# A change to a kernel

A Trainium2 kernel in raw Bass. Each change is traced through the code before it is run; then its result is given, and at the end why.

## The inputs

From the reference program:

~~~python
kernel_name = 'mk_vit_tower_d2_tok_img1024_r4_329e6b'
~~~

The reference program's inputs, by name, type and shape:

~~~text
x: float32 [32, 3, 96, 96]
L0_tok_ln1_g: float32 [768]
L0_tok_ln1_b: float32 [768]
L0_tok_W_proj: float32 [768, 256]
L0_tok_b_proj: float32 [256]
L0_tok_ln2_g: float32 [256]
L0_tok_ln2_b: float32 [256]
L0_tok_cls_token: float32 [1, 1, 256]
L0_tok_pos_emb: float32 [1, 37, 256]
L0_attn_W_Q: float32 [256, 256]
L0_attn_W_K: float32 [256, 256]
L0_attn_W_V: float32 [256, 256]
L0_attn_W_O: float32 [256, 256]
L0_attn_q_ln_w: float32 [16]
L0_attn_q_ln_b: float32 [16]
L0_attn_k_ln_w: float32 [16]
L0_attn_k_ln_b: float32 [16]
L0_attn_sparse_W_V: float32 [16, 16, 128]
L0_attn_sparse_W_O: float32 [16, 128, 16]
L0_ffn_gate_w: float32 [256, 8]
L0_ffn_w1: float32 [8, 256, 1024]
L0_ffn_b1: float32 [8, 1024]
L0_ffn_w2: float32 [8, 1024, 256]
L0_ffn_b2: float32 [8, 256]
L1_attn_W_DQ: float32 [256, 32]
L1_attn_b_DQ: float32 [32]
L1_attn_W_UQ: float32 [32, 1024]
L1_attn_b_UQ: float32 [1024]
L1_attn_W_DKV: float32 [256, 32]
L1_attn_b_DKV: float32 [32]
L1_attn_W_UK: float32 [32, 1024]
L1_attn_b_UK: float32 [1024]
L1_attn_W_UV: float32 [32, 1024]
L1_attn_b_UV: float32 [1024]
L1_attn_W_QR: float32 [32, 256]
L1_attn_b_QR: float32 [256]
L1_attn_W_KR: float32 [256, 32]
L1_attn_b_KR: float32 [32]
L1_attn_W_O: float32 [1024, 256]
L1_attn_b_O: float32 [256]
L1_ffn_router_w: float32 [16, 256]
L1_ffn_gate_up_proj: float32 [16, 256, 512]
L1_ffn_down_proj: float32 [16, 256, 256]
L1_ffn_shared_gate_w: float32 [1024, 256]
L1_ffn_shared_up_w: float32 [1024, 256]
L1_ffn_shared_down_w: float32 [256, 1024]
~~~

## The kernel

This version passes the check below. Parts that the changes do not touch are left out, as marked.

~~~python
import concourse.bass as bass
from concourse import mybir
from contextlib import ExitStack
F32 = mybir.dt.float32
BF16 = mybir.dt.bfloat16
I32 = mybir.dt.int32
U32 = mybir.dt.uint32
ALU = mybir.AluOpType
ACT = mybir.ActivationFunctionType
AX = mybir.AxisListType
P = 128
B, C, HW, PS = 32, 3, 96, 16
G = HW // PS
ED = 256
KC = ED // P
PD = C * PS * PS
PC = PD // P
NP = G * G
S = NP + 1
TOK = B * S
NT = 10
QP = 64
PAIRS = B // 2
# ... lines 24 to 27 left out
H1, DK, DC = 8, 128, 32
E1, FF1, NT1, SF = 16, 256, 25, 1024
assert NT0 == (TOK + E0 * (P - 1)) // P and NT1 == (TOK + E1 * (P - 1)) // P
BLOCKS = [(0, 512), (512, 512), (1024, TOK - 1024)]
class Chain:
    def __init__(self, engine, sem, per=None):
        self.engine, self.sem, self.per, self.base, self.n = engine, sem, per, 0, 0
    def at(self, i):
        assert self.n in (0, self.per), (self.n, self.per)
        self.base, self.n = i * self.per, 0
    def did(self, ins):
        ins.then_inc(self.sem, 1)
        self.n += 1
    def wait(self):
        self.engine.wait_ge(self.sem, self.base + self.n)
def pipelined(engine, n, *stages):
    longest = max(delay for _, delay in stages)
    def step(at, r=None):
        for f, delay in stages:
            i = at - delay
            if r is not None:
                f(r * 2 + i, i % 2, r + i // 2)
            elif 0 <= i < n:
                f(i, i % 2, i // 2)
    first = (longest + 3) // 2
    for at in range(2 * first):
        step(at)
    with engine.Fori(first, n // 2) as r:
        step(0, r)
        step(1, r)
    for at in range(2 * (n // 2), n + longest):
        step(at)
def vit_tower(nc, a, out):
    ctx = ExitStack()
    with ctx:
        def sb(name, shape, dt=F32):
            return ctx.enter_context(nc.sbuf_tensor(name, shape, dt))[:]
# ... lines 65 to 70 left out
        shuffled = nc.dram_tensor("shuffled", (HD0, S * H0, B), F32, kind="Internal").ap()
        h = sb("h", [P, NT, ED])
        xn = sb("xn", [P, NT, ED])
        xT = sb("xT", [P, KC, NT * P])
# ... lines 75 to 78 left out
        ones_row = sb("ones_row", [1, P])
        before = sb("before", [P, P], BF16)
        ones16 = sb("ones16", [P, P], BF16)
        iota_e = sb("iota_e", [P, 17 * 2])
# ... lines 83 to 88 stand in the diff
        rstd = sb("rstd", [P, NT])
        logits = sb("logits", [P, NT, E1])
        top = sb("top", [P, NT])
# ... lines 92 to 114 left out
        k_w = sb("k_w", [P, 1])
        k_b = sb("k_b", [P, 1])
        k_of = sb("k_of", [P, 4])
        down_u = sb("down_u", [P, KC, P])
        down_k = sb("down_k", [P, KC, P])
        bias_u = sb("bias_u", [P, 1])
        bias_k = sb("bias_k", [P, 1])
        keyT = sb("keyT", [P, H1 // 2, P])
        valO = sb("valO", [P, 2, ED])
# ... lines 124 to 148 left out
        qT, kT, vT, woe = (wx.take(KC, ED) for _ in range(4))
        prep = Area(R2, R3)
        wq_raw, wk_raw, wv_raw, wo_raw = (prep.take(KC, ED) for _ in range(4))
        uk_raw, uq_raw, uv_raw = (prep.take(H1 * DK) for _ in range(3))
        qr_raw = prep.take(H1, P)
# ... lines 154 to 157 left out
        sq = squares.take(2 * KC * len(BLOCKS), 512)
        emb = Area(R3, RE)
        x_a = emb.take(C, PS, HW)
# ... lines 161 to 163 left out
        woT = emb.take(KC, ED)
        b_o = emb.take(ED)
        tiled_v, tiled_o, blockM = (emb.take(P) for _ in range(3))
        sv_w, so_w = emb.take(16), emb.take(16)
        emb1 = Area(R1, R2 - 8 * KB)
        x_b = emb1.take(C, PS, HW // 2)
        patch = emb1.take(2, PD)
        patchT = emb1.take(2, PC, P)
        w_proj = emb1.take(PC, ED)
        wg_proj = emb1.take(PC, ED)
        ln1_g, ln1_b = emb1.take(PC), emb1.take(PC)
        b_proj, bias_z, ln2_g, ln2_b = (emb1.take(ED) for _ in range(4))
        zero = emb1.take(8 * ED)
        at0 = Area(R3, RE)
        kn = at0.take(KC, B, S)
# ... lines 179 to 198 left out
        lat_k = at1.take(B * S)
        keys = at1.take(H1 // 2, B * S)
# ... lines 201 to 219 left out
        rows_in, rowsT, hid, hidT, rows_out = zip(experts0, experts1)
        psum = ctx.enter_context(nc.psum_tensor("psum", [P, 8 * 512], F32))
        def bank(b, n=1):
# ... lines 223 to 230 stand in the diff
        wp = a["L0_tok_W_proj"].rearrange("(f c) e -> c f e", c=C)
        loads["proj"] = [(w_proj[:, 2 * c:2 * c + 2, :], wp[c].rearrange("(k p) e -> p k e", p=P)) for c in range(C)] + [
            (v.rearrange("p (c k) -> p c k", c=C), a[name].rearrange("(k p c) -> p c k", p=P, c=C))
            for v, name in ((ln1_g, "L0_tok_ln1_g"), (ln1_b, "L0_tok_ln1_b"))] + [
            (b_proj[0:1, :], a["L0_tok_b_proj"].rearrange("(o e) -> o e", o=1)),
            (b_o[0:1, :], a["L1_attn_b_O"].rearrange("(o e) -> o e", o=1)),
            (ln2_g, a["L0_tok_ln2_g"].rearrange("(o e) -> o e", o=1).broadcast_to((P, ED))),
            (ln2_b, a["L0_tok_ln2_b"].rearrange("(o e) -> o e", o=1).broadcast_to((P, ED)))]
        pos = a["L0_tok_pos_emb"]
        def token_runs():
            for j in range(4):
                yield 0, G, j, 1 + G * j
            for j in range(4):
                yield G, G // 2, j, 1 + G * (4 + j % 2) + G // 2 * (j // 2)
        loads["pos"] = [(h[32 * j:32 * j + 32, t:t + nt, :], pos[:, n:n + nt, :].broadcast_to((32, nt, ED)))
                        for t, nt, j, n in token_runs()]
        cls_pos = xn[0:32, NT - 1, :]
        loads["cls"] = [(h[0:32, NT - 1, :], pos[0, 0:1, :].broadcast_to((32, ED))),
# ... lines 249 to 287 left out
        load_sem = {name: sem(f"ld_{name}") for name in loads}
        def arrived(engine, name, n=None):
            engine.wait_ge(load_sem[name], 16 * (len(loads[name]) if n is None else n))
# ... lines 291 to 324 left out
        def to_tiles(c):
            y = yT[:, c, :].rearrange("p (n b) -> p n b", b=B)
            o = ctxT[:, c, :].rearrange("p (n b) -> p n b", b=B)
            yield (o[:, 0:4 * G, :].rearrange("p (t j) b -> p t j b", j=4),
                   y[:, 1:1 + 4 * G, :].rearrange("p (j t) b -> p t j b", j=4))
            late_o = o[:, 4 * G:6 * G, :].rearrange("p (u w r) b -> p w u r b", w=2, r=2)
            late_y = y[:, 1 + 4 * G:1 + 6 * G, :].rearrange("p (r w u) b -> p w u r b", r=2, w=2)
            for w in range(2):
                yield late_o[:, w], late_y[:, w]
            yield o[:, S - 1, :], y[:, 0, :]
        gathered = [sem(f"gathered{t}") for t in range(NT)]
        silu1, mixed = sem("silu1"), sem("mixed")
# ... lines 337 to 343 stand in the diff
        def prep_done(n):
            return 1 + n + 1 - (n >= MIX)
        NCUT = 9
        def halves(n):
            return [(0, 5), (5, NT)] if n else [(0, G), (G, NT)]
# ... lines 349 to 351 left out
        @block.sync
        def _(sp):
            def load(name, part=slice(None)):
# ... lines 355 to 361 stand in the diff
            sp.wait_ge(prep_zeroed, 1)
            load("attn1")
            load("pos")
            load("cls")
            load("small")
            for l in range(2):
                zx = sorted_x[l].rearrange("(n p) e -> p n e", p=P)
                for n in range(0, nt_of[l], 8):
                    m = min(8, nt_of[l] - n)
                    sp.dma_start(zx[:, n:n + m, :], zero[:, 0:m * ED].rearrange("p (n e) -> p n e", e=ED))\
# ... lines 372 to 374 left out
            load("w1", slice(0, E0 - 1))
            sp.wait_ge(q_norm, len(QK) // 2)
            sp.wait_ge(k_norm, len(QK) // 2)
            load("w2", slice(0, E0 // 2))
            sp.wait_ge(c_taken, PAIRS)
            by_source = shuffled.rearrange("d (q h) b -> h d q b", h=H0)
            by_target = shuffled.rearrange("d (h q) b -> h d (q b)", h=H0)
            for hd in range(0, H0, HEADS):
                c, r = hd // 8, HD0 * (hd % 8)
                sp.dma_start(by_source[hd:hd + HEADS],
                             ctxT[r:r + HEADS * HD0, c, :].rearrange("p (q b) -> p q b", b=B)).then_inc(spread, 16)
# ... lines 386 to 403 left out
            load("shared")
            load("gate_up")
            sp.wait_ge(w_mm, 12)
            load("down")
# ... lines 408 to 418 left out
        @block.gpsimd
        def _(pool):
            ch = Chain(pool, sem("pool_chain"))
# ... lines 422 to 435 stand in the diff
                ch.wait()
            ch.did(pool.memset(ident[:], 0.0))
            ch.did(pool.memset(block16[:], 1.0))
# ... lines 439 to 441 left out
            ch.did(pool.memset(eps_col[:], EPS))
            ch.wait()
            select(ident[:], [[-1, P]], ALU.not_equal, 1.0, 0, 1)
# ... lines 445 to 448 left out
            ch.did(pool.iota(iota_e[:], pattern=[[1, 34]], base=0, channel_multiplier=0,
                             allow_small_or_imprecise_dtypes=True))
            ch.did(pool.iota(thresholds[:], pattern=[[P, NT]], base=0, channel_multiplier=0,
# ... lines 452 to 457 stand in the diff
            pool.tensor_tensor(out=hp, in0=hp, in1=ln2_b.rearrange("p (o e) -> p o e", o=1)
                               .broadcast_to((P, NCUT, ED)), op=ALU.add).then_inc(pos_ready, 1)
            arrived(pool, "cls")
            pool.tensor_tensor(out=h[0:32, NT - 1, :], in0=h[0:32, NT - 1, :], in1=cls_pos, op=ALU.add)\
                .then_inc(pos_ready, 1)
            pool.wait_ge(embedded, 1)
            pool.wait_ge(prep_out, prep_done(len(PREP) - 1))
            for v in (q_ring, xv, v_ring, p_ring):
                last = pool.memset(v, 0.0)
# ... lines 467 to 480 stand in the diff
                for k in range(KC):
                    ins = pool.tensor_copy(xv[:, s, k, :].rearrange("p (j n) -> p j n", j=2)[:, :, 0:S],
# ... lines 483 to 488 stand in the diff
                        in0=kn[:, c, bass.ds(i * 2, 2), :].rearrange("p j (o n) -> p j o n", o=1)
                        .broadcast_to((P, 2, 4, S)),
                        in1=k_of[:].rearrange("p (o h q) -> p o h q", o=1, q=1).broadcast_to((P, 2, 4, S)),
                        op=ALU.mult).then_inc(k_ready, 1)
            def back(i, s, k):
                pool.wait_ge(p_sum, i + 1)
                pv = p_ring[:, s, :, 0:S]
                pool.tensor_tensor(out=pv, in0=pv, in1=sm[:, s, :].rearrange("p (g o) -> p g o", o=1)
                                   .broadcast_to((P, 16, S)), op=ALU.mult).then_inc(p_norm, 1)
            pipelined(pool, PAIRS, (front, 0), (back, 1))
            def scatter(l):
                pool.wait_ge(slots_ready, l + 1)
                pool.wait_ge(zero_stored, 16 * 7)
                for t in range(NT):
                    n = P if t < NT - 1 else B
# ... lines 504 to 532 left out
            pool.wait_ge(lat_ready, 6)
            pool.sem_inc(p1_norm, 1)
            def front1(i, s, k):
                pool.wait_ge(lv_mm, i)
                pool.wait_ge(p1_norm, i)
                pool.tensor_copy(lk_ring[:, s, :].rearrange("p (j n) -> p j n", j=2)[:, :, 0:S],
                                 lat_k.rearrange("p (b n) -> p b n", n=S)[:, bass.ds(i * 2, 2), :])\
                    .then_inc(lk_ready, 1)
            def back1(i, s, k):
# ... lines 542 to 544 left out
                pool.tensor_tensor(out=pv, in0=pv, in1=sm1[:, s, :].rearrange("p (g o) -> p g o", o=1)
                                   .broadcast_to((P, 8, S)), op=ALU.mult).then_inc(p1_norm, 1)
            pipelined(pool, PAIRS, (front1, 0), (back1, 1))
            scatter(1)
            store_rows(1)
            gather(1)
        @block.scalar
        def _(act):
# ... lines 553 to 560 stand in the diff
                   .then_inc(ln1_sd, 1)
            def prep_out_of_psum(n):
                what = PREP[n]
                if what == "mix":
                    return
                act.wait_ge(prep_mm, n + 2)
                src = bank(7 - n % 2)
                two = lambda v: v.rearrange("p k e -> p (k e)")
                if what in ("q", "k", "v", "woT", "woe"):
                    dst = {"q": qT, "k": kT, "v": vT, "woT": woT, "woe": woe}[what]
                    evacuated(prep_out, two(dst), src)
                elif what == "router":
                    evacuated(prep_out, two(routerT1[:]), src[:, 0:KC * E1])
                elif what == "b1":
                    evacuated(prep_out, two(b1T[:]), src[:, 0:E0 * FF0 // P])
                elif what in ("uk0", "uk1"):
                    m = 4 * (what == "uk1")
                    evacuated(prep_out, two(ukT[:, m:m + 4, :]), src)
                elif what in ("uq", "uv"):
                    evacuated(prep_out, two(uqT if what == "uq" else uvT), src[:, 0:H1 * (DC + 1)])
                elif what == "keyT":
                    evacuated(prep_out, keyT[:].rearrange("p a (r n) -> p (a r) n", r=2)[:, :, 0:DC + 1],
                              src[:, 0:H1 * (DC + 1)].rearrange("p (g n) -> p g n", g=H1))
                elif what == "valO":
                    evacuated(prep_out, two(valO[:]), src)
                elif what == "bias_o":
                    evacuated(prep_out, bias_o[:], src[:, 0:ED])
            def ln2_deviation(n, t0, t1):
                act.wait_ge(ln2_stats, n + 1)
                act.activation(sd[:, t0:t1], meanvar[:, t0:t1, 1], ACT.Sqrt, bias=eps_col[:, 0:1])\
                   .then_inc(ln2_sd, 1)
            ln1_deviation(0, 0, G)
            for t in range(NCUT):
                act.wait_ge(patch_mm, t + 1)
                if t >= 2:
# ... lines 596 to 604 stand in the diff
                        prep_out_of_psum(n)
            ln2_deviation(1, G, NCUT)
            def deviation(n, half):
                t0, t1 = halves(n)[half]
                act.wait_ge(ln_stats, 2 * n + half + 1)
                act.activation(sd[:, t0:t1], meanvar[:, t0:t1, 1], ACT.Sqrt, bias=eps_col[:, 0:1])\
                   .then_inc(ln_sd, 1)
            def layernorm(n):
                for half, (t0, t1) in enumerate(halves(n)):
                    if n or half:
                        deviation(n, half)
                    for t in range(t0, t1):
                        act.wait_ge(xT_mm, NT * n + t + 1)
                        act.activation(xT[:, :, P * t:P * t + P],
                                       bank(t % 3)[:, 0:KC * P].rearrange("p (k n) -> p k n", k=KC),
                                       ACT.Copy).then_inc(xT_ready, 1)
            deviation(0, 0)
            for n in range(2 * (NCUT - PREP_AT), len(PREP)):
                prep_out_of_psum(n)
            layernorm(0)
            for b, (v0, v1) in enumerate(QK_BATCHES + [(len(QK), len(QK))]):
                for v in range(v0, v1):
                    n = BLOCKS[QK[v][2]][1]
                    act.wait_ge(raw_ready, v + 1)
                    act.activation(sq[:, v, 0:n], bank(v % 4)[:, 0:n], ACT.Square).then_inc(sq_ready, 1)
                if b:
# ... lines 631 to 636 left out
                    for v in range(u0, u1):
                        n = BLOCKS[QK[v][2]][1]
                        act.wait_ge(log_ready, v + 1)
                        act.activation(sq[:, v, 0:n], sq[:, v, 0:n], ACT.Exp, scale=-0.5).then_inc(inverse_ready, 1)
            act.wait_ge(q_norm, len(QK) // 2)
# ... lines 642 to 649 left out
            def values(i, s, k):
                act.wait_ge(v_mm, i + 2)
                act.wait_ge(c_mm, i)
                for half in range(2):
                    for j in range(2):
                        cols = lambda v: v.rearrange("p (g two d) -> p g two d", two=2, d=HD0)[:, :, half, :]
                        act.activation(cols(v_ring[64 * half:64 * half + 64, s, j, :]),
                                       cols(bank(6)[64 * j:64 * j + 64, 0:ED]), ACT.Copy).then_inc(v_ready, 1)
# ... lines 658 to 668 left out
            for dst, src in to_tiles(0):
                act.activation(dst, src, ACT.Copy).then_inc(tile_order, 1)
# ... lines 671 to 673 left out
            for n in range(3):
                act.wait_ge(ohT_mm, n + 1)
                m = min(4, NT - 4 * n)
                act.activation(onehotT[0:E0, 4 * n:4 * n + m, :].rearrange("p t n -> p (t n)"),
                               bank(5 + n)[0:E0, 0:P * m], ACT.Copy).then_inc(ohT_ready, 1)
# ... lines 679 to 682 left out
            def xfront(i, s, k):
                act.wait_ge(rows_mm[0], i + 2)
                act.activation(rowsT[0][:, s], bank(0)[:, 0:KC * P].rearrange("p (k n) -> p k n", k=KC), ACT.Copy)\
# ... lines 686 to 694 left out
            pipelined(act, NT0, (expert_of_bias, 2), (xfront, 0), (xback, 2))
# ... lines 696 to 698 left out
            for which in range(2):
                for c0, n in BLOCKS:
                    act.wait_ge(lat_mm, v + 1)
                    if which == 0:
# ... lines 703 to 715 stand in the diff
                    r = slice(64 * half, 64 * half + 64)
                    act.activation(u_ring[r, s, :, QP * half:QP * half + QP],
                                   lat_u[r, bass.ds(i * 2, 2), :], ACT.Copy).then_inc(u_ready, 1)
            def values1(i, s, k):
                act.wait_ge(lv_mm, i + 2)
                act.wait_ge(c1_mm, i)
                for half in range(2):
                    for j in range(2):
                        act.activation(lat_v[64 * half:64 * half + 64, s, j, DC * half:DC * half + DC],
                                       bank(6)[64 * j:64 * j + 64, 0:DC], ACT.Copy).then_inc(lv_ready, 1)
# ... lines 726 to 738 left out
            for v in range(12):
                act.wait_ge(w_mm, v + 1)
                if v < 8:
                    dst = (gT if v < 4 else upT)[:, v % 4 // 2, 512 * (v % 2):512 * (v % 2) + 512]
                else:
                    dst = dT[:, 2 * (v - 8):2 * (v - 8) + 2, :].rearrange("p c e -> p (c e)")
                act.activation(dst, bank(v % 2), ACT.Copy).then_inc(w_ready, 1)
# ... lines 746 to 761 left out
            def xback1(i, s, k):
                act.wait_ge(hidT_mm[1], i + 2)
                act.wait_ge(y_mm[1], i)
                act.activation(hidT[1][:, s, 0:2, :].rearrange("p c n -> p (c n)"), bank(4)[:, 0:2 * P], ACT.Copy)\
                   .then_inc(hidT_ready[1], 1)
            pipelined(act, NT1, (xfront1, 0), (xback1, 2), (xsilu1, 1))
# ... lines 768 to 770 left out
        def _(dve):
            ch = Chain(dve, sem("dve_chain"))
            def wide(v, n):
                return v.rearrange("p (g o) -> p g o", o=1).broadcast_to((v.shape[0], v.shape[1], n))
            def over(v, n):
# ... lines 776 to 802 stand in the diff
            def norm1(t):
                if t >= 2:
                    dve.wait_ge(patch_mm, t - 1)
                dve.tensor_scalar(patch[:, t % 2].rearrange("p (c i w) -> p c i w", c=C, i=PS), patch_of(t),
                                  meanvar[:, t, 0:1], rstd[:, t:t + 1], ALU.subtract, ALU.mult).then_inc(patch_ready, 1)
            def take_z(t):
                dve.wait_ge(z_mm, t + 1)
                if t == 0:
                    dve.wait_ge(prep_out, 1)
                dve.tensor_tensor(out=xn[:, t, :], in0=bank(4 + t % 2)[:, 0:ED], in1=bias_z, op=ALU.add)\
                   .then_inc(z_taken, 1)
            def z_stats(t):
# ... lines 815 to 817 left out
                ch.did(dve.bn_stats(stats[:, t, 0, :], xn[:, t, :]))
            def ln2(t0, t1):
# ... lines 820 to 823 left out
            def embed(t0, t1, n):
                dve.wait_ge(ln2_sd, n)
                ch.did(dve.reciprocal(rstd[:, t0:t1], sd[:, t0:t1]))
                dve.wait_ge(pos_ready, 2)
                for t in range(t0, t1):
                    ch.did(dve.scalar_tensor_tensor(out=xn[:, t, :], in0=xn[:, t, :], scalar=meanvar[:, t, 0:1],
                                                    in1=ln2_g, op0=ALU.subtract, op1=ALU.mult))
                ch.wait()
                for t in range(t0, t1):
                    ch.did(dve.scalar_tensor_tensor(out=h[:, t, :], in0=xn[:, t, :], scalar=rstd[:, t:t + 1],
                                                    in1=h[:, t, :], op0=ALU.mult, op1=ALU.add))
                ch.wait()
            def head_sums(which):
                if which == 0:
                    arrived(dve, "attn0")
                    ch.did(dve.tensor_reduce(sv_w[0:H0, :], sparse_v[0:H0], axis=AX.X, op=ALU.add))
                    return
                ch.did(dve.tensor_reduce(so_w[0:H0, :], sparse_o[0:H0].rearrange("p k d -> p d k"), axis=AX.X,
                                         op=ALU.add))
                ch.wait()
                for dst, src in ((tiled_v, sv_w), (tiled_o, so_w)):
                    last = dve.tensor_copy(dst[0:H0, :].rearrange("p (r d) -> p r d", d=HD0), over(src[0:H0, :], 8))
# ... lines 846 to 851 stand in the diff
                    ln1(G, NCUT)
                if t == G - 1:
                    dve.wait_ge(ln1_sd, 2)
                    ch.did(dve.reciprocal(rstd[:, G:NCUT], sd[:, G:NCUT]))
                    ch.wait()
                if t + 1 < NCUT:
                    norm1(t + 1)
                take_z(t - 1)
                if t >= 2:
# ... lines 861 to 877 stand in the diff
                    dve.sem_inc(embedded, 1)
            arrived(dve, "small")
            dve.tensor_tensor(out=k_of[:], in0=block16[:, 0:4, 0], in1=block16[:, 4:8, 0], op=ALU.add)\
               .then_inc(khead_ready, 1)
            def layernorm(n, bring=None):
                for half, (t0, t1) in enumerate(halves(n)):
                    if bring:
                        bring(t0, t1)
                    for t in range(t0, t1):
                        ch.did(dve.bn_stats(stats[:, t, 0, :], h[:, t, :]))
                    ch.wait()
                    for t in range(t0, t1):
                        last = dve.bn_aggr(meanvar[:, t, :], stats[:, t, 0, :])
                    last.then_inc(ln_stats, 1)
                    dve.wait_ge(ln_sd, 2 * n + half + 1)
                    ch.did(dve.reciprocal(rstd[:, t0:t1], sd[:, t0:t1]))
                    ch.wait()
                    for t in range(t0, t1):
                        dve.tensor_scalar(xn[:, t, :], h[:, t, :], meanvar[:, t, 0:1], rstd[:, t:t + 1],
                                          ALU.subtract, ALU.mult).then_inc(xn_ready, 1)
            layernorm(0, embed_rest)
            def qk_parts(v):
                which, c, bl = QK[v]
                c0, n = BLOCKS[bl]
                n0 = c0 // B
                if which:
                    return [(kn[:, c].rearrange("p b n -> p n b")[:, n0:n0 + n // B, :], 0, n // B)]
                seq = qn[:, c].rearrange("p b n -> p n b")
                parts = []
                for t in range(n0 // 4, (n0 + n // B) // 4):
                    q0 = 4 * t - n0
                    if t < G:
                        parts.append((seq[:, 1 + t:1 + t + 3 * G + 1:G, :], q0, 4))
                    else:
                        for j1 in range(2):
                            at = 1 + 4 * G + G // 2 * j1 + t - G
                            parts.append((seq[:, at:at + G + 1:G, :], q0 + 2 * j1, 2))
                if n0 + n // B == S:
                    parts.append((seq[:, 0:1, :], S - 1 - n0, 1))
                return parts
            dve.wait_ge(embedded, 1)
            for v in range(len(QK)):
                dve.wait_ge(qk_mm, v + 1)
                src = bank(v % 4).rearrange("p (n b) -> p n b", b=B)
                for dst, q0, m in qk_parts(v):
# ... lines 923 to 938 stand in the diff
            def fmax(i, s, k):
                chf.at(i)
                dve.wait_ge(s_mm, i + 2)
# ... lines 942 to 946 left out
                dve.tensor_tensor(out=p_ring[:, s, :, 0:S].rearrange("p (j g) n -> p j g n", j=2), in0=sc,
                                  in1=mx[:, s, :].rearrange("p (j g o) -> p j g o", j=2, o=1)
                                  .broadcast_to((P, 2, 8, S)), op=ALU.subtract).then_inc(s_taken, 1)
            def fctx(i, s, k):
                dve.wait_ge(c_mm, i + 2)
                dve.tensor_copy(ctxT.rearrange("p c (n b) -> p c b n", b=B)[:, :, bass.ds(i * 2, 2), :],
                                bank(7)[:, 0:4 * S].rearrange("p (c j n) -> p c j n", c=2, j=2)).then_inc(c_taken, 1)
            def fsum(i, s, k):
                chs.at(i)
# ... lines 956 to 960 left out
            def add_heads(made, taken):
                def bring(t0, t1):
                    for t in range(t0, t1):
                        dve.wait_ge(made, t + 1)
                        m = P if t < NT - 1 else B
                        dve.tensor_tensor(out=h[0:m, t, :], in0=h[0:m, t, :], in1=bank(4 + t % 4)[0:m, 0:ED],
                                          op=ALU.add).then_inc(o_taken, 1)
                    dve.wait_ge(o_taken, taken + t1)
                return bring
            dve.wait_ge(reshuffled, 16 * H0 // HEADS)
            for dst, src in to_tiles(1):
                dve.tensor_copy(dst, src).then_inc(tile_order, 1)
# ... lines 973 to 1097 left out
            def shared_hidden(bl):
                n = BLOCKS[bl][1]
                if bl:
                    dve.wait_ge(sho_mm, 4 * bl)
                for f in range(SF // P):
# ... lines 1103 to 1105 left out
                    dve.tensor_tensor(out=sT[:, f, 0:n], in0=bank(2 + v % 2)[:, 0:n], in1=sg[:, v % 2, 0:n],
                                      op=ALU.mult).then_inc(sT_ready, 1)
            def shared_out(bl):
                c0, n = BLOCKS[bl]
# ... lines 1110 to 1116 left out
            def take_hid1(i, s, k):
                dve.wait_ge(hidT_mm[1], i)
                dve.wait_ge(silu1, i + 1)
                dve.tensor_tensor(out=hid[1][:, s, FF1:2 * FF1], in0=bank(2 + s)[:, FF1:2 * FF1], in1=hid[1][:, s, 0:FF1],
                                  op=ALU.mult).then_inc(hid_ready[1], 1)
# ... lines 1122 to 1124 left out
            for t in range(NT):
                m = P if t < NT - 1 else B
                dve.wait_ge(gathered[t], 2 * 16)
                dve.tensor_tensor(out=h[0:m, t, :], in0=h[0:m, t, :], in1=xn[0:m, t, :], op=ALU.add)\
# ... lines 1129 to 1134 left out
        def _(pe):
            def product(dst, terms):
                for n, (l, r) in enumerate(terms):
                    last = pe.matmul(dst, l, r, start=n == 0, stop=n == len(terms) - 1)
                return last
            for ahead in (v_mm, s_mm, c_mm, t_mm, lv_mm, s1_mm, c1_mm, t1_mm, *rows_mm, *hidT_mm, *y_mm):
# ... lines 1141 to 1149 stand in the diff
                what = PREP[n]
                if n == 0:
                    arrived(pe, "attn0")
                    pe.wait_ge(averages_ready, 1)
                elif what == "uk0":
                    arrived(pe, "attn1")
                elif what == "router":
                    arrived(pe, "small")
                if n >= 2:
                    if n - 2 == MIX:
                        pe.wait_ge(mixed, 1)
                    pe.wait_ge(prep_out, prep_done(n - 2))
# ... lines 1162 to 1187 left out
                elif what == "keyT":
                    for hd in range(H1):
                        o = (DC + 1) * hd
                        pe.matmul(b[:, o:o + DC + 1], ukT[:, hd, :], uqT[:, hd, :], start=True, stop=False)
                        last = pe.matmul(b[:, o:o + DC + 1], qr_raw[0:DC + 1, hd, :], ident[0:DC + 1, 0:DC + 1],
                                         start=False, stop=True)
                elif what == "valO":
                    for hd in range(H1):
                        r, half = 32 * (hd // 2), hd % 2
                        last = pe.matmul(b[r:r + 32, ED * half:ED * half + ED], uvT[:, hd, 0:DC], wo1_raw[:, hd, :],
                                         start=True, stop=True)
                elif what == "bias_o":
                    last = product(b[:, 0:ED], [(uvT[:, hd, DC:DC + 1].broadcast_to((P, P)), wo1_raw[:, hd, :])
                                                for hd in range(H1)] + [(ones_row[0:1, :], b_o[0:1, :])])
                elif what == "mix":
                    pe.wait_ge(tiled_ready, 1)
                    last = pe.matmul(b[:, 0:P], tiled_o[0:H0, :], tiled_v[0:H0, :], start=True, stop=True)
                elif what == "woe":
                    pe.wait_ge(mixed, 1)
# ... lines 1207 to 1213 stand in the diff
                    if t >= 2:
                        pe.wait_ge(patchT_ready, t - 1)
                    for c in range(PC):
# ... lines 1217 to 1222 stand in the diff
                    if u >= 2:
                        pe.wait_ge(z_taken, u - 1)
                    product(bank(4 + u % 2)[:, 0:ED], [(patchT[:, u % 2, c, :], wg_proj[:, c, :]) for c in range(PC)])\
# ... lines 1226 to 1229 left out
            for n in range(2 * (NCUT + 1 - PREP_AT), len(PREP)):
                prep_step(n)
            def layernorm(n, router=None):
                def route_tile(t):
                    if router is not None:
                        pe.wait_ge(xT_ready, NT * n + t + 1)
                        E = router.shape[2]
                        last = product(bank(3)[:, E * t:E * t + E], [(xT[:, k, P * t:P * t + P], router[:, k, :])
# ... lines 1238 to 1240 left out
                for t in range(NT):
                    pe.wait_ge(xn_ready, NT * n + t + 1)
                    if t >= 3:
                        pe.wait_ge(xT_ready, NT * n + t - 2)
# ... lines 1245 to 1251 left out
                pe.wait_ge(xT_ready, NT * (n + 1))
            layernorm(0)
            pe.wait_ge(prep_out, prep_done(len(PREP) - 1))
            for b, (v0, v1) in enumerate(QK_BATCHES + [(len(QK), len(QK))]):
                for v in range(v0, v1):
                    which, c, bl = QK[v]
                    c0, n = BLOCKS[bl]
                    if v >= 4:
                        pe.wait_ge(sq_ready, v - 3)
                    w = kT if which else qT
                    product(bank(v % 4)[:, 0:n], [(w[:, k, P * c:P * c + P], xT[:, k, c0:c0 + n]) for k in range(KC)])\
                        .then_inc(qk_mm, 1)
                if b:
                    for u in range(*QK_BATCHES[b - 1]):
                        n = BLOCKS[QK[u][2]][1]
                        pe.wait_ge(sq_ready, u + 1)
                        if u >= 4:
                            pe.wait_ge(log_ready, u - 3)
# ... lines 1270 to 1279 stand in the diff
                for j in range(2):
                    for c in range(KC):
                        last = pe.matmul(bank(2 * s + j)[:, 4 * S * c:4 * S * c + 4 * S], q_ring[:, s, c, j, :],
                                         k_ring[s][:, c, j, :, :], start=True, stop=True)
                last.then_inc(s_mm, 1)
            def turn0(i, s, k):
# ... lines 1286 to 1291 left out
            def context0(i, s, k):
# ... lines 1293 to 1295 left out
                for g in range(8):
                    j, c, pair = g // 4, g // 2 % 2, g % 2
                    for half in range(2):
                        r = 32 * (half * 2 + pair)
                        heads = c * 4 + half * 2 + pair
                        last = pe.matmul(bank(7)[r:r + 32, (2 * c + j) * S:(2 * c + j) * S + S],
# ... lines 1302 to 1308 stand in the diff
                    m = P if t < NT - 1 else B
                    if t >= 4:
                        pe.wait_ge(o_taken, before_ + t - 3)
                    product(bank(4 + t % 4)[0:m, 0:ED], [(tokens(c, t), w[:, c, :]) for c in range(2)])\
                        .then_inc(done, 1)
            pe.wait_ge(tile_order, 8)
            heads_out(lambda c, t: ctxT[:, c, P * t:P * t + (P if t < NT - 1 else B)], woe, o_mm, 0)
            layernorm(1, gate_w0)
            def turn_shared_weights():
                arrived(pe, "shared")
# ... lines 1319 to 1381 left out
            def out0(i, s, k):
# ... lines 1383 to 1385 left out
                product(bank(6)[:, 0:ED], [(hidT[0][:, s, c, :], w2[:, bass.ds(e * (FF0 // P * ED) + ED * c, ED)])
                                           for c in range(FF0 // P)]).then_inc(y_mm[0], 1)
            pipelined(pe, NT0, (expert_of(0, "hidden"), 1), (expert_of(0, "out"), 2), (turn_rows(0), 0), (turn_hidden0, 2), (hidden0, 1), (out0, 2))
            pe.wait_ge(y_ready[0], NT0)
            for t in range(NT):
                pe.wait_ge(o_taken, NT + max(0, t - 3))
                pe.matmul(bank(4 + t % 4)[:, 0:ED], onehotT[0:E0, t, :], b2[:], start=True, stop=True).then_inc(bias2_mm, 1)
            layernorm(2)
# ... lines 1394 to 1410 stand in the diff
                pe.wait_ge(lk_ready, i + 1)
                pe.wait_ge(lv_ready, i * 4)
                turned(bank(6)[:, 0:P], lk_ring[:, s, :]).then_inc(lv_mm, 1)
                pe.wait_ge(u_ready, i * 2 + 2)
                pe.wait_ge(s1_taken, i)
                for j in range(2):
                    last = pe.matmul(bank(s)[:, 4 * S * j:4 * S * j + 4 * S], u_ring[:, s, j, :],
                                     keys[:, :, bass.ds(i * (2 * S) + S * j, S)], start=True, stop=True)
# ... lines 1419 to 1437 left out
            pe.wait_ge(c1_taken, 2 * PAIRS)
# ... lines 1439 to 1441 left out
            def shared_block(bl):
                c0, n = BLOCKS[bl]
# ... lines 1444 to 1453 left out
                pe.wait_ge(sT_ready, (bl + 1) * (SF // P))
# ... lines 1455 to 1501 left out
~~~

## The check

Each version is built for the chip and then run in the instruction-level simulator with its race detector on. The run must end, and the outputs must be finite and agree with the reference within bounds. A version can fail by a data race, a semaphore race, a deadlock, NaN or inf, wrong values, a read of memory that it has not written, or a refusal by the build. The simulator fills memory that was never written with NaN and refuses most reads of bytes that still belong to an earlier tile.

## Change 1, to the kernel above

~~~diff
--- before.py
+++ after.py
@@ -83,6 +83,7 @@
         thresholds = sb("thresholds", [P, NT])
         lower_e = sb("lower_e", [P, E1, E1])
         eps_col = sb("eps_col", [P, 1])
+        warm = sb("warm", [P, 1])
         stats = sb("stats", [P, NT, 3, 6])
         meanvar = sb("meanvar", [P, NT, 2])
         sd = sb("sd", [P, NT])
@@ -223,8 +224,9 @@
             return psum[:, 512 * b:512 * (b + n)]
         x = a["x"]
         loads = {}
-        loads["x_a"] = [(x_a[32 * r:32 * r + 32, :, :, :].rearrange("p c i w -> p c (i w)"),
-                         x[:, :, PS * r:PS * (r + 1), :].rearrange("b c i w -> b c (i w)")) for r in range(4)]
+        for c in range(C):
+            loads[f"x_a{c}"] = [(x_a[:, c].rearrange("p i w -> p (i w)"),
+                                 x[:, c, 0:4 * PS, :].rearrange("b (r i) w -> r b (i w)", r=4))]
         loads["x_b"] = [(x_b[64 * wh + 32 * r:64 * wh + 32 * r + 32, c, :, :],
                          x[:, c, PS * (4 + r):PS * (5 + r), 48 * wh:48 * wh + 48])
                         for wh in range(2) for r in range(2) for c in range(C)]
@@ -337,7 +339,7 @@
         QK = [(which, c, n) for which in range(2) for c in range(KC) for n in range(len(BLOCKS))]
         QK_BATCHES = [(0, 6), (6, 9), (9, 12)]
         SCALE0, SCALE1 = HD0 ** -0.5, (DK + DC) ** -0.5
-        PREP = ["q", "k", "v", "woT", "uk0", "uk1", "uq", "uv", "keyT", "mix", "router", "woe", "b1", "valO",
+        PREP = ["q", "k", "v", "woT", "uk0", "uk1", "uq", "mix", "uv", "keyT", "router", "woe", "b1", "valO",
                 "bias_o"]
         PREP_AT = 5
         MIX = PREP.index("mix")
@@ -355,7 +357,8 @@
                 with nc.allow_non_contiguous_dma(reason="columns of a few vectors"):
                     for dst, src in loads[name][part]:
                         sp.dma_start(dst, src).then_inc(load_sem[name], 16)
-            load("x_a")
+            for c in range(C):
+                load(f"x_a{c}")
             load("proj")
             load("x_b")
             load("attn0")
@@ -422,14 +425,6 @@
             def zeroed(*views):
                 for v in views:
                     ch.did(pool.memset(v, 0.0))
-            zeroed(keyT[:], down_u[:], down_k[:], bias_u[:], bias_k[:], uk_raw, uq_raw, uv_raw, qr_raw, zero,
-                   h[:, NT - 1, :])
-            ch.wait()
-            for v, at in ((bias_u, DC), (bias_u, 64 + DC), (bias_k, 2 * DC)):
-                ch.did(pool.affine_select(out=v[:], in_=v[:], pattern=[[0, 1]], compare_op=ALU.not_equal,
-                                          fill=1.0, base=-at, channel_multiplier=1))
-                ch.wait()
-            pool.memset(ones_row[:], 1.0).then_inc(prep_zeroed, 1)
             def select(v, pattern, op, fill, base, mult):
                 ch.did(pool.affine_select(out=v, in_=v, pattern=pattern, compare_op=op, fill=fill, base=base,
                                           channel_multiplier=mult))
@@ -452,6 +447,14 @@
                              allow_small_or_imprecise_dtypes=True))
             ch.wait()
             pool.sem_inc(consts_ready, 1)
+            zeroed(keyT[:], down_u[:], down_k[:], bias_u[:], bias_k[:], uk_raw, uq_raw, uv_raw, qr_raw, zero,
+                   h[:, NT - 1, :])
+            ch.wait()
+            for v, at in ((bias_u, DC), (bias_u, 64 + DC), (bias_k, 2 * DC)):
+                ch.did(pool.affine_select(out=v[:], in_=v[:], pattern=[[0, 1]], compare_op=ALU.not_equal,
+                                          fill=1.0, base=-at, channel_multiplier=1))
+                ch.wait()
+            pool.memset(ones_row[:], 1.0).then_inc(prep_zeroed, 1)
             arrived(pool, "pos")
             arrived(pool, "proj")
             hp = h[:, 0:NCUT, :]
@@ -467,14 +470,6 @@
                 ch.did(last)
             ch.wait()
             pool.sem_inc(at0_zeroed, 1)
-            for v, (which, c, bl) in enumerate(QK):
-                if which:
-                    c0, n = BLOCKS[bl]
-                    pool.wait_ge(inverse_ready, v + 1)
-                    part = kn[:, c].rearrange("p b n -> p n b")[:, c0 // B:(c0 + n) // B, :]
-                    pool.tensor_tensor(out=part, in0=part, in1=sq[:, v, 0:n].rearrange("p (n b) -> p n b", b=B),
-                                       op=ALU.mult).then_inc(k_norm, 1)
-            pool.wait_ge(khead_ready, 1 + len(QK) // 2)
             ln_tok = xT.rearrange("p k (n b) -> p k b n", b=B)
             def front(i, s, k):
                 pool.wait_ge(v_mm, i)
@@ -483,6 +478,8 @@
                                            ln_tok[:, k, bass.ds(i * 2, 2), 0:S])
                     ins.then_inc(xv_ready, 1)
                 pool.wait_ge(s_mm, i)
+                if isinstance(i, int) and i == 0:
+                    pool.wait_ge(khead_ready, 1 + len(QK) // 2)
                 for c in range(KC):
                     pool.tensor_tensor(
                         out=k_ring[s][:, c],
@@ -553,8 +550,8 @@
             def evacuated(sems, dst, src, **kw):
                 ins = act.activation(dst, src, ACT.Copy)
                 ins.then_inc(sems, 1)
-            act.wait_ge(prep_mm, 1)
-            evacuated(prep_out, bias_z, bank(6)[:, 0:ED])
+            act.wait_ge(consts_ready, 1)
+            act.activation(warm[:], eps_col[:], ACT.Sqrt)
             def ln1_deviation(n, t0, t1):
                 act.wait_ge(ln1_stats, n + 1)
                 act.activation(sd[:, t0:t1], meanvar[:, t0:t1, 1], ACT.Sqrt, bias=eps_col[:, 0:1])\
@@ -596,9 +593,12 @@
                     act.wait_ge(z_mm, t - 1)
                 act.activation(patchT[:, t % 2].rearrange("p c n -> p (c n)"),
                                bank(2 * (t % 2), 2)[:, 0:PD], ACT.Copy).then_inc(patchT_ready, 1)
+                if t == 1:
+                    act.wait_ge(prep_mm, 1)
+                    evacuated(prep_out, bias_z, bank(6)[:, 0:ED])
                 if t == 2:
                     ln1_deviation(1, G, NCUT)
-                if t == NCUT - 1:
+                if t == NCUT - 2:
                     ln2_deviation(0, 0, G)
                 if t >= PREP_AT:
                     for n in range(2 * (t - PREP_AT), 2 * (t - PREP_AT) + 2):
@@ -703,13 +703,13 @@
                         dst = lat_u.rearrange("p b n -> p n b")[:, c0 // B:(c0 + n) // B, :]
                     else:
                         dst = lat_k.rearrange("p (b n) -> p n b", n=S)[:, c0 // B:(c0 + n) // B, :]
-                    act.activation(dst, bank(v % 2)[:, 0:n].rearrange("p (n b) -> p n b", b=B), ACT.Identity,
+                    act.activation(dst, bank(v % 4)[:, 0:n].rearrange("p (n b) -> p n b", b=B), ACT.Identity,
                                    bias=(bias_k if which else bias_u)[:, 0:1]).then_inc(lat_ready, 1)
                     v += 1
             for v in range(12):
                 c0, n = BLOCKS[v % 3]
                 act.wait_ge(keys_mm, v + 1)
-                act.activation(keys[:, v // 3, c0:c0 + n], bank(2 + v % 2)[:, 0:n], ACT.Copy).then_inc(keys_ready, 1)
+                act.activation(keys[:, v // 3, c0:c0 + n], bank(4 + v % 4)[:, 0:n], ACT.Copy).then_inc(keys_ready, 1)
             def queries1(i, s, k):
                 act.wait_ge(s1_mm, i)
                 for half in range(2):
@@ -776,27 +776,24 @@
                 return v.rearrange("p (o g) -> p o g", o=1).broadcast_to((v.shape[0], n, v.shape[1]))
             for credit in (hid_ready[1], s_taken, s1_taken):
                 dve.sem_inc(credit, 1)
+            def patch_of(t):
+                return x_a[:, :, :, PS * t:PS * t + PS] if t < G else x_b[:, :, :, PS * (t - G):PS * (t - G) + PS]
+            def ln1(t0, t1):
+                for c in range(C):
+                    if t0 == 0:
+                        arrived(dve, f"x_a{c}")
+                    for t in range(t0, t1):
+                        ch.did(dve.bn_stats(stats[:, t, c, :], patch_of(t)[:, c]))
+                ch.wait()
+                for t in range(t0, t1):
+                    last = dve.bn_aggr(meanvar[:, t, :], stats[:, t, :, :].rearrange("p c s -> p (c s)"))
+                last.then_inc(ln1_stats, 1)
+            ln1(0, G)
             dve.wait_ge(consts_ready, 1)
             blk = block16[:, :, :].rearrange("p j i -> p (j i)")
             ch.did(dve.tensor_scalar(average[:], blk, 1.0 / HD0, None, ALU.mult))
             ch.wait()
             dve.tensor_tensor(out=centre[:], in0=ident[:], in1=average[:], op=ALU.subtract).then_inc(averages_ready, 1)
-            def patch_of(t):
-                return x_a[:, :, :, PS * t:PS * t + PS] if t < G else x_b[:, :, :, PS * (t - G):PS * (t - G) + PS]
-            def ln1(t0, t1):
-                for t in range(t0, t1):
-                    for c in range(C):
-                        ch.did(dve.bn_stats(stats[:, t, c, :], patch_of(t)[:, c]))
-                ch.wait()
-                for t in range(t0, t1):
-                    last = dve.bn_aggr(meanvar[:, t, :], stats[:, t, :, :].rearrange("p c s -> p (c s)"))
-                last.then_inc(ln1_stats, 1)
-            arrived(dve, "x_a")
-            ln1(0, G)
-            arrived(dve, "proj")
-            for c in range(PC):
-                last = dve.tensor_scalar(wg_proj[:, c, :], w_proj[:, c, :], ln1_g[:, c:c + 1], None, ALU.mult)
-            last.then_inc(folded, 1)
             dve.wait_ge(ln1_sd, 1)
             ch.did(dve.reciprocal(rstd[:, 0:G], sd[:, 0:G]))
             ch.wait()
@@ -846,6 +843,10 @@
                 last.then_inc(tiled_ready, 1)
             norm1(0)
             norm1(1)
+            arrived(dve, "proj")
+            for c in range(PC):
+                last = dve.tensor_scalar(wg_proj[:, c, :], w_proj[:, c, :], ln1_g[:, c:c + 1], None, ALU.mult)
+            last.then_inc(folded, 1)
             for t in range(1, NCUT):
                 if t == 2:
                     arrived(dve, "x_b")
@@ -861,17 +862,17 @@
                     z_stats(t - 2)
                 if t == G - 3 or t == G - 2:
                     head_sums(t - (G - 3))
-                if t == NCUT - 1:
+                if t == NCUT - 2:
                     dve.wait_ge(patch_ready, G)
                     ln2(0, G)
-            embed(0, G, 1)
+                    embed(0, G, 1)
+            dve.wait_ge(prep_mm, 1 + PREP.index("mix") + 1)
+            dve.scalar_tensor_tensor(out=blockM, in0=bank(7 - PREP.index("mix") % 2)[:, 0:P], scalar=1.0 / (P * P),
+                                     in1=blk, op0=ALU.mult, op1=ALU.mult).then_inc(mixed, 1)
             z_stats(NCUT - 2)
             take_z(NCUT - 1)
             z_stats(NCUT - 1)
             ln2(G, NCUT)
-            dve.wait_ge(prep_mm, 1 + PREP.index("mix") + 1)
-            dve.scalar_tensor_tensor(out=blockM, in0=bank(7 - PREP.index("mix") % 2)[:, 0:P], scalar=1.0 / (P * P),
-                                     in1=blk, op0=ALU.mult, op1=ALU.mult).then_inc(mixed, 1)
             def embed_rest(t0, t1):
                 if t0:
                     embed(G, NCUT, 2)
@@ -923,16 +924,19 @@
                     last = dve.tensor_copy(dst, src[:, q0:q0 + m, :])
                 last.then_inc(raw_ready, 1)
             dve.wait_ge(raw_ready, len(QK) // 2)
-            for v in range(len(QK) // 2):
+            for v in range(len(QK)):
+                if v == len(QK) // 2:
+                    dve.wait_ge(raw_ready, len(QK))
                 dve.wait_ge(inverse_ready, v + 1)
                 inverse = sq[:, v].rearrange("p (n b) -> p n b", b=B)
                 for dst, q0, m in qk_parts(v):
                     last = dve.tensor_tensor(out=dst, in0=dst, in1=inverse[:, q0:q0 + m, :], op=ALU.mult)
-                last.then_inc(q_norm, 1)
-            for v in range(len(QK) // 2, len(QK)):
-                dve.wait_ge(k_norm, v - len(QK) // 2 + 1)
-                part = qk_parts(v)[0][0]
-                dve.tensor_scalar(part, part, k_w[:, 0:1], k_b[:, 0:1], ALU.mult, ALU.add).then_inc(khead_ready, 1)
+                if v < len(QK) // 2:
+                    last.then_inc(q_norm, 1)
+                else:
+                    last.then_inc(k_norm, 1)
+                    dve.wait_ge(k_norm, v - len(QK) // 2 + 1)
+                    dve.tensor_scalar(dst, dst, k_w[:, 0:1], k_b[:, 0:1], ALU.mult, ALU.add).then_inc(khead_ready, 1)
             chf = Chain(dve, sem("dve_chain_max0"), 1)
             chs = Chain(dve, sem("dve_chain_sum0"), 1)
             dve.wait_ge(at0_zeroed, 1)
@@ -1141,9 +1145,6 @@
                 pe.sem_inc(ahead, 1)
             pe.wait_ge(consts_ready, 1)
             pe.wait_ge(prep_zeroed, 1)
-            arrived(pe, "proj")
-            product(bank(6)[:, 0:ED], [(ln1_b[:, c:c + 1].broadcast_to((P, P)), w_proj[:, c, :]) for c in range(PC)]
-                    + [(ones_row[0:1, :], b_proj[0:1, :])]).then_inc(prep_mm, 1)
             def turned(dst, src, ident_n=P):
                 return pe.transpose(dst, src, ident[0:ident_n, 0:ident_n])
             def prep_step(n):
@@ -1207,7 +1208,6 @@
                     for m in range(KC):
                         last = pe.matmul(b[:, ED * m:ED * m + ED], blockM, woT[:, m, :], start=True, stop=True)
                 last.then_inc(prep_mm, 1)
-            pe.wait_ge(folded, 1)
             for t in range(NCUT + 1):
                 if t < NCUT:
                     pe.wait_ge(patch_ready, t + 1)
@@ -1217,6 +1217,12 @@
                         last = pe.transpose(bank(2 * (t % 2), 2)[:, P * c:P * c + P], patch[:, t % 2, P * c:P * c + P],
                                             ident[:])
                     last.then_inc(patch_mm, 1)
+                if t == 1:
+                    arrived(pe, "proj")
+                    product(bank(6)[:, 0:ED], [(ln1_b[:, c:c + 1].broadcast_to((P, P)), w_proj[:, c, :])
+                                               for c in range(PC)]
+                            + [(ones_row[0:1, :], b_proj[0:1, :])]).then_inc(prep_mm, 1)
+                    pe.wait_ge(folded, 1)
                 if t:
                     u = t - 1
                     pe.wait_ge(patchT_ready, u + 1)
@@ -1270,10 +1276,11 @@
                         pe.matmul(bank(4 + u % 4)[:, 0:n], average[:], sq[:, u, 0:n], start=True, stop=True)\
                           .then_inc(var_mm, 1)
             pe.wait_ge(log_ready, len(QK))
-            def scores0(i, s, k):
+            def values0(i, s, k):
                 pe.wait_ge(xv_ready, i * 2 + 2)
                 pe.wait_ge(v_ready, i * 4)
                 product(bank(6)[:, 0:ED], [(xv[:, s, c, :], vT[:, c, :]) for c in range(KC)]).then_inc(v_mm, 1)
+            def scores0(i, s, k):
                 pe.wait_ge(q_ready, i * 2 + 2)
                 pe.wait_ge(k_ready, i * 2 + 2)
                 pe.wait_ge(s_taken, i)
@@ -1302,7 +1309,7 @@
                                          v_ring[:, s, j, 32 * heads:32 * heads + 32], pT[s][:, 2 * g + half, :],
                                          start=True, stop=True)
                 last.then_inc(c_mm, 1)
-            pipelined(pe, PAIRS, (turn0, 2), (scores0, 0), (context0, 2))
+            pipelined(pe, PAIRS, (turn0, 2), (values0, 0), (scores0, 0), (context0, 2))
             pe.wait_ge(c_taken, PAIRS)
             def heads_out(tokens, w, done, before_):
                 for t in range(NT):
@@ -1394,17 +1401,17 @@
             v = 0
             for w in (down_u, down_k):
                 for c0, n in BLOCKS:
-                    if v >= 2:
-                        pe.wait_ge(lat_ready, v - 1)
-                    product(bank(v % 2)[:, 0:n], [(w[:, k, :], xT[:, k, c0:c0 + n]) for k in range(KC)])\
+                    if v >= 4:
+                        pe.wait_ge(lat_ready, v - 3)
+                    product(bank(v % 4)[:, 0:n], [(w[:, k, :], xT[:, k, c0:c0 + n]) for k in range(KC)])\
                         .then_inc(lat_mm, 1)
                     v += 1
             pe.wait_ge(lat_ready, 6)
             for v in range(12):
                 c0, n = BLOCKS[v % 3]
-                if v >= 2:
-                    pe.wait_ge(keys_ready, v - 1)
-                pe.matmul(bank(2 + v % 2)[:, 0:n], keyT[:, v // 3, :], lat_k[:, c0:c0 + n], start=True, stop=True)\
+                if v >= 4:
+                    pe.wait_ge(keys_ready, v - 3)
+                pe.matmul(bank(4 + v % 4)[:, 0:n], keyT[:, v // 3, :], lat_k[:, c0:c0 + n], start=True, stop=True)\
                   .then_inc(keys_mm, 1)
             pe.wait_ge(keys_ready, 12)
             def scores1(i, s, k):
~~~

### Trace

**1. Inventory of the diff, in order.**
- `warm` [P,1] F32 is added in SBUF (4 bytes per partition).
- `x_a` becomes three loads `x_a0..2`, each with its own semaphore.
- `PREP`: "mix" moves from index 9 to 7, "uv" to 8 and "keyT" to 9.
- `sp` issues the three loads.
- Pool: the `prep_zeroed` block moves after `consts_ready`.
- Pool: the k normalisation loop and the wait `khead_ready` >= 7 are removed. The wait goes into `front`, at i == 0, after the `xv` copies.
- ACT: the `bias_z` evacuation moves to t == 1; a Sqrt into `warm` is added; `ln2_deviation(0)` moves to t == 7.
- ACT: the latent evacuation uses banks v%4 and the keys use 4+v%4.
- DVE: `ln1` runs before `consts_ready`, channel outer; `folded` moves after `norm1(1)`; `ln2(0,G)` and `embed` move to t == 7; the mix product moves earlier; DVE takes over the k normalisation.
- PE: the bias product and the `folded` wait move to t == 1; `values0` is split from `scores0`; bank rotations become 4 deep.

**2. x_a load.** The destination `x_a[:, c]` is [128, 1536]. The source is [4, 32, 1536], with row r*32+b holding `x[b, c, 16r+i, w]`. That is the old placement 32r+b. Unequal shapes with equal element order already occur in the store into `by_source` ([HEADS, d, q, b] from [HEADS*HD0, q, b]). DVE waits 16 for each channel before that channel's `bn_stats`, and `norm1` runs after all three. Closed.

**3. warm.** Does ACT read `eps_col` after its write? Pool's `ch.did(pool.memset(eps_col...))` is followed by `ch.wait()`, then `pool.sem_inc(consts_ready, 1)`, and ACT waits for that. Nothing reads `warm`. The removed `prep_mm` wait had also covered `eps_col`; the new wait replaces it.

**4. bias_z at t == 1.** PE at t=1 gives `patch_mm` 2, then the product into bank 6, then `prep_mm` 1, then waits for `folded`. DVE gives `folded` after `norm1(0)` and `norm1(1)`, which need only `ln1_sd` 1 and no PE work. ACT at t=1 takes patch 1, then bank 6. Could prep n=1 overwrite bank 6 at t=5 too early? PE with u=4 waits `z_taken` 3, and `take_z(0)` waits `prep_out` 1, so the evacuation is complete. `ones_row` is covered by PE's `prep_zeroed` wait. The edge holds.

**5. PREP order.** MIX = 7, bank 6. n=7 waits `prep_done(5)` = 7 (bias_z plus items 0..5). n=8 (bank 7) waits `prep_done(6)` = 8. n=9 (keyT, bank 6) waits `mixed` and `prep_done(7)` = 1+7+1-1 = 8, which includes uq at index 6. n=10 waits `prep_done(8)` = 9, that is bias_z, 0..6 and 8. The counts agree.
Does DVE's earlier wait for `prep_mm` 9 cause a cycle? By ACT's loop and the bounds `2 * (NCUT + 1 - PREP_AT)`, PE does n=6,7 at t=8 (the exact loop lines are left out). n=7 needs `prep_out` 7 from ACT at t=7, and `tiled_ready` from DVE at t=4. ACT at t=7 needs `ln2_stats` 1, which DVE gives at its own t=7. No cycle.

**6. ln2 at t == 7.** After `z_stats(5)`, tiles 0..5 are complete, as `ln2(0,G)` needs. DVE's `take_z(6)` needs `z_mm` 7 from PE at t=7, which needs `patchT_ready` 7 from ACT at t=6. `embed` waits `ln2_sd` 1 and `pos_ready` 2; Pool's path to `pos_ready` waits only for loads and for Pool's own instructions in the printed lines. `rstd[0:G]` was last read by `norm1(5)`, covered by `patch_ready` >= G. It ends without a fault.

**7. k normalisation on DVE.** v runs 6..11 and `qk_parts` gives one part, so `dst` is the whole kn block. For the last block n=160, m=5. `inverse_ready` v+1 precedes the product, `k_norm` v-5 precedes the `tensor_scalar`, and `khead_ready` ends at 1+6 = 7. `sp` still gets `k_norm` 6. Correct.

**8. Pool after the removed block.** The waits that went with it are `inverse_ready` 7..12 and `khead_ready` >= 7, both ahead of `front(0)`. What now orders `front(0)`'s first instructions?
They are `pool.wait_ge(v_mm, i)` with i=0, met at once, then for each k a `pool.tensor_copy` into `xv[:, 0, k]` from `ln_tok[:, k, bass.ds(i * 2, 2), 0:S]`. `ln_tok` is `xT`. This reads two images' columns across all ten tiles of `xT`. Only after the copies come `s_mm` >= 0 and the new `khead_ready` >= 7.

Who writes `xT`? ACT in `layernorm(0)`: `act.activation(xT[:, :, P * t:P * t + P], ...)` for t=0..9, raising `xT_ready`. Pool has no printed wait on `xT_ready`. The hunks and the neighbouring lines number through from `sem_inc(at0_zeroed, 1)` to this copy, leaving no hidden line.

**9. Do Pool's earlier waits imply it?** `embedded` 1: DVE increments it in `embed_rest`, called as `bring(t0, t1)` at the start of half 1 of `layernorm(0)`. DVE then still has to compute `bn_stats`, `ln_stats` 2 and the xn of tiles 6..9. So `xT` columns 768 onward are written strictly later along that chain.
`prep_out` >= `prep_done(14)` = 15: ACT finishes the remaining prep before it calls `layernorm(0)`, so this too precedes every `xT` write. The `pool_chain` waits are for Pool's own instructions.

The memsets of `q_ring`, `xv`, `v_ring` and `p_ring` only spend time. The Trainium skill's architecture page says that engines run in parallel and synchronise only through semaphores, and that unsynchronised concurrent access is a hazard. No edge runs from ACT's `xT` writes to Pool's read.

In the old code `khead_ready` 7 followed `raw_ready`, hence `qk_mm`, hence PE's `xT_ready` >= 10, so the read was ordered. That edge is gone for i=0. For i=1, `front(0)`'s wait on 7 comes first on Pool, so only the first pair is exposed. The isinstance guard does work: `pipelined` with longest delay 1 calls steps 0..3 with Python integers.

**10. Remaining places.** `values0` before `scores0` at the same delay keeps PE's order. Latent banks v%4 wait `lat_ready` v-3, and keys 4+v%4 wait `keys_ready` v-3, matching ACT. Scores start after `keys_ready` 12. The last earlier users of banks 4-7 were read by DVE before the last layernorm's xn. Bank 3's users in the left-out lines are not judged.

**11. Weighing.** The one fault is Pool's copy from `xT` in `front(0)`, unordered with ACT's `xT` writes for `layernorm(0)`. The missing edge exists on every schedule, so a race detector should report it, unless the copy runs ahead of the `xT` writes and fails first as a read of memory not yet written. Stale or unwritten bytes would be a timing-dependent consequence. The forecast is a data race on `xT`.

Verdict before the run: it fails with a data race (chance of passing: 4 in 100).

### Result

The version failed with a data race.

~~~text
RaceCondition: Single-core race (core 0)
READ(xT) without proper synchronization with prior op WRITE(xT) which is Activation instruction #31, but this READ is only synchronized with Activation instructions through #30.
Prior Instruction I-782 : ACT Activation wait:S[xT_mm]>=1 out=[dt.float32@xT_set:[[2560, 128], [1280, 2], [1, 128]]] in=[dt.float32@psum_set:[[4096, 128], [1, 256]], 0, 1, 0] func=ActivationFunctionType.Copy  update:S[xT_ready]++1
Current Instruction I-330 :  PL TensorCopy wait:S[v_mm]>=0 out=[dt.float32@arena_set+29152:[[39936, 128], [64, 2], [1, 37]]] in=[dt.float32@xT_set:[[2560, 128], [1, 2], [32, 37]]]  update:S[xv_ready]++1
~~~

## Trying a fix

Steps 8 and 9 found it: Pool's I-330, the front(0) copy from xT with only v_mm >= 0, is unordered with ACT's I-782, which writes xT and raises xT_ready. A repair must give Pool one wait for all NT increments of layernorm(0) before front.

~~~diff
--- before.py
+++ after.py
@@ -471,4 +471,5 @@
             ch.wait()
             pool.sem_inc(at0_zeroed, 1)
+            pool.wait_ge(xT_ready, NT)
             ln_tok = xT.rearrange("p k (n b) -> p k b n", b=B)
             def front(i, s, k):
~~~

Ten increments of xT_ready are exactly layernorm(0)'s ten writes, so every column of xT is ordered before Pool's first copy. No cycle arises: ACT's writes need at most the memsets and embedding that Pool has already served. The khead_ready wait still guards kn. The remaining risk is a second fault behind this one, in the wider bank rotations or the moved DVE work, partly in left-out lines; it seems small. Chance of passing: 87 in 100.

The patched version passed the check.

The run confirms that the patched version passes in the simulator; it was not run on a chip. `pool.wait_ge(xT_ready, NT)` cures the fault without excess order, since `front(0)` reads all ten tiles, and it gives up no part of the change. The try's "must give Pool one wait for all NT increments" is too strong: moving the `khead_ready` wait above the copies would also order them, at the price of holding them behind the k normalisation.

## Why change 1 failed

The deciding rule is the Trainium skill's, from its architecture page: engines order only through semaphores, and unsynchronised concurrent access is a real hazard. Before the change, `pool.wait_ge(khead_ready, 1 + len(QK) // 2)` ahead of `front` protected the copies; its chain ran back through `raw_ready` and `qk_mm` to PE's wait on `xT_ready`. On a chip, the failing version could read stale `xT` for the first pair; this was not run.

The trace in hindsight. The forecast of a data race on `xT` was right. Steps 8 and 9 decided it: they listed the waits lost with the removed block and showed that `embedded` and `prep_out` do not cover the `xT` writes.

Step 5 leaned in part on left-out loop lines, and step 10 left bank 3's users unjudged. The patched version keeps those edits and passed, which settles both doubts for the simulator only; no run tested those hunks alone.

To carry over. When a wait is moved below some instructions of its engine, or a block with waits is removed, list every buffer that the instructions now ahead of it read or write, and find for each what still orders them after the earlier accesses that conflict with them; here the `khead_ready` wait had also covered `xT`.
